# A change to a kernel

A Trainium2 kernel in raw Bass. Each change is traced through the code before it is run; then its result is given, and at the end why.

## The inputs

From the reference program:

~~~python
kernel_name = 'mk_flamingo_gated_d1_seqx_r4_f5b802'
~~~

The reference program's inputs, by name, type and shape:

~~~text
x: float32 [4, 512, 512]
ctx_512: float32 [4, 512, 128]
g_xattn: float32 [1]
g_ffn: float32 [1]
L0_xattn_Wq: float32 [128, 128]
L0_xattn_Wk: float32 [128, 128]
L0_xattn_gamma_raw: float32 []
L0_ffn_gate_w: float32 [8, 512]
L0_ffn_w1: float32 [8, 1024, 512]
L0_ffn_w2: float32 [8, 512, 1024]
L0_ffn_w3: float32 [8, 1024, 512]
~~~

## The kernel

This version passes the check below. Parts that the changes do not touch are left out, as marked.

~~~python
from contextlib import ExitStack
import concourse.bass as bass
from concourse import mybir
F32 = mybir.dt.float32
F32R = mybir.dt.float32r
BF16 = mybir.dt.bfloat16
F16 = mybir.dt.float16
I8 = mybir.dt.int8
I32 = mybir.dt.int32
U32 = mybir.dt.uint32
ALU = mybir.AluOpType
ACT = mybir.ActivationFunctionType
AX = mybir.AxisListType
P = 128
# ... lines 15 to 22 left out
E, I = 8, 1024
DC = D // P
IC = I // P
COLS = 512
PAIR = 2 * TB
PICKS = 2 * PAIR
EARLY, WRITTEN = 1, 2
PER = TOKENS // P + 2 * EARLY
PLACES = E * PER
# ... lines 32 to 34 left out
GROUPS, OPS, OPW = 3, 4, 1024
# ... lines 36 to 49 left out
HUGE = float(2 ** 100)
# ... lines 51 to 54 left out
MOST = 2 * TOKENS // P
BODY_ROWS = 3 * (PER // 2)
NEVER = float(MOST)
FIRST, END, PAIR_TURN, WIDE_AT, THIRD_AT, WIDE_TURN, FRESH_AT, WIDE_SO_FAR, WIDE_IN_ALL = range(9)
ENTRIES, ENTRY_ROW = 9, 12
def build(nc, x, xT, ctxT, wq_rows, wk_rows, gateT, weights, gains, out):
# ... lines 61 to 69 left out
    with stack:
        def sb(name, shape, dt=F32, on=stack):
            return on.enter_context(nc.sbuf_tensor(name, shape, dt))
        def sem(name):
            return stack.enter_context(nc.semaphore(name))
        raw = sb("raw", [P, GROUPS, OPS * OPW])
        w_hi = [sb(f"w{q}_hi", [P, OPS, OPW], F32R) for q in range(2)]
        w_lo = [sb("w0_lo", [P, OPS, OPW], F32R)]
# ... lines 78 to 90 left out
        rows_now = sb("rows_now", [P, 3], I32)
        rows_taken = sb("rows_taken", [P, 3], I32)
        part1 = ExitStack()
        front = sb("front", [P, TILES * N + 4096 + WORK_END], F32, part1)
        S = front[:, 0:TILES * N].rearrange("p (t n) -> p t n", n=N)
# ... lines 96 to 153 left out
        chosen = pick[:, :, :].rearrange("p (i k) e -> p i k e", k=2)
        weighed = rank8[:, :, :].rearrange("p (i k) e -> p i k e", k=2)
        mask = sb("mask", [P, PAIR, E], BF16, part1)
        before = sb("before", [P, 3, E], BF16, part1)
        mask_sum = sb("mask_sum", [P, E], F32, part1)
        region_row = sb("region_row", [P, PAIR, E], F32, part1)
        place_of = weighed
        place_f = sb("place_f", [P, PAIR, 2], F32, part1)
        place_i = sb("place_i", [P, PAIR, 2], I32, part1)
        column_i = sb("column_i", [P, PAIR, 2], I32, part1)
        column = sb("column", [P, 2, PAIR, 2], F32, part1)
        slot = sb("slot", [P, 2, PAIR, 2], F32, part1)
        early_slot = sb("early_slot", [P, PAIR], F32, part1)
        meta = sb("meta", [P, B, TB, ROW - D], F32, part1)
        from_one = sb("from_one", [P, 2 * P], F16, part1)
        columns = sb("columns", [P, PLACES], F16, part1)
        number_h = sb("number_h", [P, TILES], F16, part1)
        number = sb("number", [P, TILES], F32, part1)
        pad_row = sb("pad_row", [P, 3], F32, part1)
# ... lines 173 to 178 stand in the diff
        blk_1 = sb("blk_1", [P, E], F32, part1)
        part1.close()
        xtile = sb("xtile", [P, ROW])
        xT_hi = sb("xT_hi", [P, DC, P], F32R)
        xT_lo = sb("xT_lo", [P, DC, P], F32R)
        act_g = sb("act_g", [P, 2, COLS])
        h = sb("h", [P, 2, COLS])
        hT_hi = sb("hT_hi", [P, 2, COLS], F32R)
        hT_lo = sb("hT_lo", [P, 2, COLS], F32R)
        y = sb("y", [P, D])
        w_hi.append(sb("w2_hi", [P, OPS, OPW], F32R))
        w2_lo = sb("w2_lo", [P, OPS, OPW], F32R)
        w_lo.append(sb("w1_lo", [P, OPS, OPW], F32R))
        w_lo.append(w2_lo)
        x_body = sb("x_body", [P, 3, ROW])
        y_body = sb("y_body", [P, 2, D])
        xT_body_hi = sb("xT_body_hi", [P, DC, WIDE_COLS], F32R)
        xT_body_lo = sb("xT_body_lo", [P, DC, WIDE_COLS], F32R)
        ctx_sb = work[:, 0:2048].rearrange("p (b n) -> p b n", b=B)
# ... lines 198 to 214 left out
        SLOTS = PICKS * P // 2
        in_slot = [r[:, 0:SLOTS].bitcast(F16).rearrange("p (m s) -> p m s", s=P) for r in routing]
        in_column = [r[:, SLOTS:SLOTS + PICKS * PLACES // 2].bitcast(F16).rearrange("p (m c) -> p m c", m=PICKS) for r in routing]
        early_hot = [in_slot[k][:, 0:PAIR, :] for k in (0, 0, 1)]
        squares = [scratch[:, 0:TB * N].rearrange("p (i n) -> p i n", n=N), A[2]]
        turned = [scratch[0:E, TB * N + N * k:TB * N + N * (k + 1)] for k in range(2)] + [S[0:E, 3 * TB + k, :] for k in range(2)]
        table_f = scratch[:, SCRATCH - ENTRIES * E:SCRATCH]
        over_half_f, odd_f, wide, over_half, odd = (scratch[:, SCRATCH - (ENTRIES + k) * E:SCRATCH - (ENTRIES + k - 1) * E] for k in range(1, 6))
        over_half, odd = over_half.bitcast(I32), odd.bitcast(I32)
        body_rows = scratch[:, TB * N:TB * N + E * BODY_ROWS]
        row_shift = scratch[:, TB * N + E * BODY_ROWS:TB * N + E * BODY_ROWS + 3 * PLACES].rearrange("p (j c) -> p j c", j=3)
        by_chunk = [[w[:, :, :].rearrange("p k (c w m) -> p k c w m", c=DC, w=2) for w in ws] for ws in (w_hi[0:2], w_lo[0:2])]
        by_rows = [w[:, :, :].rearrange("p k (c n) -> p k c n", c=DC) for w in (*w_hi[0:2], *w_lo[0:2])]
        raw_by_rows = [raw[:, q, :].rearrange("p (k c n) -> p k c n", k=OPS, c=DC) for q in range(2)]
        h_chunk_hi = hT_hi[:, :, :].rearrange("p s n -> p (s n)")
        h_chunk_lo = hT_lo[:, :, :].rearrange("p s n -> p (s n)")
        y_tiles = [y[:, :], y_body[:, 0, :], y_body[:, 1, :]]
        token_i = meta[:, :, :, TOKEN - D].bitcast(I32)
        even = [S[:, TB * k:TB * (k + 1), :] for k in (0, 1, 2, 1)]
        bank = [stack.enter_context(nc.psum_tensor(f"bank{k}", [P, COLS], F32)) for k in range(8)]
# ... lines 235 to 241 stand in the diff
        scores_ps = [bank[k][:, 128:128 + PAIR * E].rearrange("p (i e) -> p i e", e=E) for k in (7, 5)]
        rank_ps = [bank[k][:, 0:PAIR * E].rearrange("p (i e) -> p i e", e=E) for k in (7, 5)]
        early_ps = bank[7][:, PAIR * E:PAIR * E + 1]
        total_ps = bank[5][:, PAIR * E:PAIR * E + E]
        early_row_ps = bank[7][:, 96:98]
        turned_ps = [bank[k][0:E, :] for k in (4, 6, 4, 6)]
        rows_ps = bank[6][:, 0:PLACES]
        wqk_in, gate_in, gain_in_s = sem("wqk_in"), sem("gate_in"), sem("gain_in_s")
        ctx_in = [sem(f"ctx_in{b}") for b in range(B)]
        x_in = [sem(f"x_in{b}") for b in range(B)]
        xT_in = [sem(f"xT_in{b}") for b in range(B)]
        raw_in = [sem(f"raw_in{q}") for q in range(GROUPS)]
        raw_in_0 = [sem(f"raw_in_0_{q}") for q in range(GROUPS)]
        hi_in = [sem(f"hi_in{q}") for q in range(2)]
        consts = sem("consts")
        wqk_mm, wqk_set = sem("wqk_mm"), sem("wqk_set")
        qk_mm, qk_out, sim_mm, sim_out = sem("qk_mm"), sem("qk_out"), sem("sim_mm"), sem("sim_out")
        sim_moments, sd_set = sem("sim_moments"), sem("sd_set")
# ... lines 260 to 267 left out
        ln1_set, ln2_set, third_added, blank_in = sem("ln1_set"), sem("ln2_set"), sem("third_added"), sem("blank_in")
        sig_set, A_set, AA_mm, x1_set = sem("sig_set"), sem("A_set"), sem("AA_mm"), sem("x1_set")
        x1_stored = [sem(f"x1_stored{b}") for b in range(B)]
        x1_found, meta_found = [sem(f"x1_found{b}") for b in range(B)], [sem(f"meta_found{q}") for q in range(2)]
        scores_mm, meta_set = sem("scores_mm"), sem("meta_set")
        turned_mm, turned_out = sem("turned_mm"), sem("turned_out")
        gate_sums, gate_set, base_mm, base_out, even_out = sem("gate_sums"), sem("gate_set"), sem("base_mm"), sem("base_out"), sem("even_out")
        ones_set, mean_set, spread_set = sem("ones_set"), sem("mean_set"), sem("spread_set")
        lead_set, share_set, mask_set, rank_mm = sem("lead_set"), sem("share_set"), sem("mask_set"), sem("rank_mm")
        place_set, slot_set, column_set, rows_mm = sem("place_set"), sem("slot_set"), sem("column_set"), sem("rows_mm")
        early_hot_set, early_row_mm, early_row_set = sem("early_hot_set"), sem("early_row_mm"), sem("early_row_set")
        table_set, pool_step = sem("table_set"), sem("pool_step")
        hi_set = [sem(f"hi_set{q}") for q in range(GROUPS)]
        lo_set = [sem(f"lo_set{q}") for q in range(GROUPS)]
        xtile_free, y_out = sem("xtile_free"), sem("y_out")
        xtile_in, xn_set, xT_mm, xhi_set, xT_set = sem("xtile_in"), sem("xn_set"), sem("xT_mm"), sem("xhi_set"), sem("xT_set")
        gate_mm, piece_done = [sem("gate_mm0"), sem("gate_mm1")], [sem(f"piece_done{q}") for q in range(GROUPS)]
        silu_set, h_set = [sem("silu_set0"), sem("silu_set1")], [sem("h_set0"), sem("h_set1")]
        hT_mm, hhi_set = [sem("hT_mm0"), sem("hT_mm1")], [sem("hhi_set0"), sem("hhi_set1")]
# ... lines 287 to 293 stand in the diff
        def entries(eng, e, needed=(FIRST,)):
            _, values = nc.values_load_multi_w_load_instructions(table[0:1, bass.ds(e * ENTRY_ROW, ENTRIES)], engines=[eng.engine], min_val=0, max_val=MOST,
                                                                   skip_runtime_bounds_check_because="tabulate() counts bodies, of which there are fewer than MOST")
            bounded = {FIRST: MOST - 1, WIDE_SO_FAR: E}
            return [nc.s_assert_within(v, 0, bounded[k]) if k in needed else v for k, v in enumerate(values)]
        block = stack.enter_context(nc.Block())
        @block.sync
        def _(sp):
            sp.dma_start(wq[:, :], wq_rows).then_inc(wqk_in, 16)
            sp.dma_start(wk[:, :], wk_rows).then_inc(wqk_in, 16)
            for b in range(B):
                sp.dma_start(ctx_sb[:, b, :], ctxT[:, b, :]).then_inc(ctx_in[b], 16)
            sp.dma_start(gate_w[:, :, :], gateT).then_inc(gate_in, 16)
            for b in range(B):
                sp.dma_start(xT_in_raw[b], xT[b]).then_inc(xT_in[b], 16)
            for b in range(B):
                sp.dma_start(xb[:, b, :, :], x_tiles[b]).then_inc(x_in[b], 16)
            sp.dma_start(raw[:, 0, :], w_groups[0, 0]).then_inc(raw_in_0[0], 16)
            sp.wait_ge(consts, 1)
            sp.dma_start(found[P + PAIR * P:P + TOKENS, :].rearrange("(i p) d -> p i d", p=P),
                         pad.unsqueeze(1).to_broadcast([P, PAIR, ROW])).then_inc(blank_in, 16)
            sp.wait_ge(base_mm, B)
            sp.dma_start(raw[:, 1, :], w_groups[0, 1]).then_inc(raw_in_0[1], 16)
            sp.wait_ge(masked_set, TILES)
            sp.wait_ge(spread_x_set, B)
            sp.dma_start(raw[:, 2, :], w_groups[0, 2]).then_inc(raw_in_0[2], 16)
            def store_x1(b):
                sp.wait_ge(x1_set, TB * (b + 1))
                if b >= 2:
                    sp.wait_ge(blank_in, 16)
                sp.dma_start(found_x[b], xb[:, b, :, :]).then_inc(x1_found[b], 16)
                sp.dma_start(out_tiles[b], xb[:, b, :, :]).then_inc(x1_stored[b], 16)
            def store_meta(q):
                sp.wait_ge(meta_set, q + 1)
                sp.dma_start(found_meta[q], meta[:, 2 * q:2 * q + 2, :, :].rearrange("p b i n -> p (b i) n")).then_inc(meta_found[q], 16)
            store_x1(0)
            store_x1(1)
            store_meta(0)
            sp.wait_ge(xtile_in, 16)
            store_x1(2)
            store_x1(3)
            store_meta(1)
            def next_weights(e):
                for q in range(GROUPS):
                    next_weights_of(e, q)
# ... lines 339 to 345 stand in the diff
        def _(pool):
            nc.gpsimd.memset(half_pow[:, :], 0.5)
            nc.gpsimd.memset(rsqrt_pow[:, :], -0.5)
            nc.gpsimd.memset(ident[:, :], 0.0)
            nc.gpsimd.memset(no_shift[:, :], 0)
            nc.gpsimd.memset(upper[:, :], 1.0)
            nc.gpsimd.memset(ones_b[:, :], 1.0)
            nc.gpsimd.memset(ones_f[:, :], 1.0)
            nc.gpsimd.memset(huge[:, :], 0.0)
            nc.gpsimd.memset(minus_huge[:, :], 0.0)
            nc.gpsimd.memset(flag_sum[:, :], 0.0)
            nc.gpsimd.memset(gate_c[:, :, E], 1.0)
            nc.gpsimd.memset(pads, 0.0)
            nc.gpsimd.memset(before[:, 0, :], 0.0)
            nc.gpsimd.memset(ones, 1.0).then_inc(ones_set, 1)
            nc.gpsimd.iota(rank8[:, :, :], [[0, TILES], [1, 8]], 1, 0, allow_small_or_imprecise_dtypes=True)
            nc.gpsimd.iota(expert_no[:, :], [[1, E]], 0, 0, allow_small_or_imprecise_dtypes=True)
            nc.gpsimd.iota(region_row[:, :, :], [[0, PAIR], [REGION, E]], 0, 0, allow_small_or_imprecise_dtypes=True)
            nc.gpsimd.iota(token_i, [[P, TILES]], 0, 1)
# ... lines 365 to 368 left out
            nc.gpsimd.iota(pad_row[:, 0:1], [[0, 1]], 1 - P, 1, allow_small_or_imprecise_dtypes=True)
            nc.gpsimd.iota(pad_row[:, 1:3], [[P, 2]], TOKENS + 1, 1, allow_small_or_imprecise_dtypes=True)
# ... lines 371 to 381 left out
            nc.gpsimd.memset(least[:, 0:1], float(WRITTEN + 2))
# ... lines 383 to 411 left out
            def columns_of(q, picks):
                pool.wait_ge(place_set, q + 1)
                for m in picks:
                    last = nc.gpsimd.tensor_scalar(in_column[q][:, m, :], columns[:, :], column[:, q, m // 2, m % 2:m % 2 + 1], 1.0,
                                                   ALU.is_equal, ALU.mult)
                if m == PICKS - 1:
# ... lines 418 to 439 left out
            gather(rows_now[:, 0:1])
# ... lines 441 to 443 left out
            row_scales(3)
            columns_of(0, range(8, PICKS))
            pool.wait_ge(y_added, 16)
            for b in range(B):
                pool.wait_ge(x1_stored[b], 16)
            def add_y(g):
                pool.wait_ge(y_set, g + 1)
                nc.gpsimd.tensor_tensor(y_row[:, 0:1], token_out[:, 0:1], no_shift[:, 0:1], ALU.add)
                pool.drain()
                nc.gpsimd.indirect_dma_start(
                    out, bass.IndirectOffsetOnAxis(ap=y_row[:, 0:1], axis=0), y[:, :], None,
                    bounds_check=TOKENS + 3 * P - 1, oob_is_err=True, compute_op=ALU.add,
                ).then_inc(y_added, 16)
            def gather_body(n):
                pool.wait_ge(rows_set, n + 1)
                nc.gpsimd.tensor_tensor(rows_taken[:, :], rows_now[:, :], no_shift[:, :], ALU.add)
                pool.drain()
                for j in range(3):
# ... lines 462 to 468 stand in the diff
                    bounds_check=TOKENS + 3 * P - 1, oob_is_err=True, compute_op=ALU.add,
                ).then_inc(added, 16)
            def add_body(n):
                pool.wait_ge(y_set, n)
                nc.gpsimd.tensor_tensor(y_row[:, :], token_out[:, :], no_shift[:, :], ALU.add)
                pool.drain()
                add_tile(0, P, y_added)
                add_tile(1, P, y_added)
            for b in range(2, B):
                pool.wait_ge(x1_found[b], 16)
            pool.wait_ge(meta_found[1], 16)
            pool.wait_ge(xtile_free, 1)
            gather(rows_now[:, 0:1])
            columns_of(1, range(PICKS))
            add_y(0)
            gather_body(0)
            add_y(1)
            pool.wait_ge(table_set, 1)
            with pool.Fori(0, E) as e:
                of = entries(pool, e)
                wide_at = of[WIDE_AT]
                with pool.Fori(of[FIRST], of[END]) as n:
                    nth = pool.snap(n + 1)
                    gather_body(nth)
                    with pool.If(n == 0):
                        pool.nop()
                    with pool.Else():
                        add_body(n + WRITTEN)
                        with pool.If(n == of[THIRD_AT]):
                            add_tile(2, P // 2, third_added)
                        with pool.Else():
                            pool.nop()
                    pool.nop()
            end = pool.value_load(table[0:1, (E - 1) * ENTRY_ROW + END:(E - 1) * ENTRY_ROW + END + 1], min_val=1, max_val=MOST)
            wide_in_all = pool.value_load(table[0:1, E * ENTRY_ROW - ENTRY_ROW + WIDE_IN_ALL:E * ENTRY_ROW - ENTRY_ROW + WIDE_IN_ALL + 1], min_val=0, max_val=E)
            add_body(end + WRITTEN)
            with pool.If(entries(pool, E - 1, ())[WIDE_AT] < MOST):
                add_tile(2, P // 2, third_added)
# ... lines 507 to 513 stand in the diff
            pe.wait_ge(wqk_in, 32)
            nc.tensor.matmul(bank[7][:, 0:P], wq[:, :], wk[:, :], start=True, stop=True).then_inc(wqk_mm, 1)
            def project(b):
                pe.wait_ge(ctx_in[b], 16)
                nc.tensor.matmul(bank[4 + b % 2][:, :], wqk[:, :], ctx_sb[:, b, :], start=True, stop=True).then_inc(qk_mm, 1)
            pe.wait_ge(wqk_set, 1)
            project(0)
            project(1)
            for b in range(B):
                pe.wait_ge(qk_out, b + 1)
                for i in range(TB):
                    if b > 0:
                        pe.wait_ge(sim_out, TB * (b - 1) + i + 1)
                    nc.tensor.matmul(bank[i][:, :], QT[b][:, i * P:(i + 1) * P], ctx_sb[:, b, :], start=True, stop=True).then_inc(sim_mm, 1)
                if b + 2 < B:
                    project(b + 2)
            pe.wait_ge(gate_in, 16)
            pe.wait_ge(ones_set, 1)
            for c in range(DC):
# ... lines 533 to 617 left out
            def all_blocks(q):
                pe.wait_ge(slot_set, q + 1)
                pe.wait_ge(column_set, q + 1)
                for m in range(PICKS):
                    last = nc.tensor.matmul(rows_ps, in_slot[q][:, m, :], in_column[q][:, m, :], start=(q == 0 and m == 0),
                                            stop=(q == 1 and m == PICKS - 1))
                last.then_inc(rows_mm, 1)
# ... lines 625 to 633 left out
            def first_layer(s, which, c):
                into = (GATE if which == 0 else UP)[s]
                last = three(bank[into][:, :].rearrange("p (k m) -> p k m", k=OPS), xT_hi[:, c, :], xT_lo[:, c, :],
# ... lines 637 to 646 left out
            def turn_last():
                half = P // 2
                for c in range(DC):
                    last = nc.tensor.transpose(bank[X_LAST][:, c * half:(c + 1) * half], x_body[0:half, 2, c * P:(c + 1) * P], ident[0:half, 0:half])
# ... lines 651 to 681 left out
            for g in range(WRITTEN):
# ... lines 683 to 700 left out
                    if g == 0:
                        pe.wait_ge(lo_set[1], c + 1)
                    first_layer(1, 0, c)
                if g == 0:
                    early_blocks(2)
                pe.wait_ge(h_set[0], nth)
                transpose_h(0)
                for c in range(2, DC):
                    first_layer(1, 1, c).then_inc(piece_done[1], 1)
                pe.wait_ge(hT_set[0], nth)
                if g == 0:
                    pe.wait_ge(lo_set[2], 1)
                pe.wait_ge(y_out, nth)
                second_layer([0])
                pe.wait_ge(h_set[1], nth)
                if g == 0:
                    pe.wait_ge(place_set, 2)
                transpose_h(1)
# ... lines 719 to 729 stand in the diff
                    second_layer([2 * k, 2 * k + 1]).then_inc(piece_done[2], 1)
            def up_or_gate(k, which, cols):
                s, j = k // OPS, k % OPS
                into = bank[UP_BODY] if which else bank[GATE[k % 2]]
                for c in range(DC):
                    last = three(into[:, 0:cols], by_chunk[0][s][:, j, c, which, :], by_chunk[1][s][:, j, c, which, :],
                                 xT_body_hi[:, c, 0:cols], xT_body_lo[:, c, 0:cols], c == 0, c == DC - 1)
                return last
            def y_of(k, tiles):
                at = k % 3 * WIDE_COLS
                w_cols = slice(k % 2 * COLS, (k % 2 + 1) * COLS)
                for j, (first, rows) in enumerate(tiles):
                    cols = slice(at + first, at + first + rows)
                    last = three(bank[Y_BODY[j]][0:rows, :], h_chunk_hi[:, cols], h_chunk_lo[:, cols], w_hi[2][:, k // 2, w_cols],
                                 w_lo[2][:, k // 2, w_cols], k == 0, k == IC - 1)
                last.then_inc(y_chunk_mm, 1)
            pe.wait_ge(table_set, 1)
            with pe.Fori(0, E) as e:
                split = [pe.snap(e * OPS + j + 1) for j in range(OPS)]
                of = entries(pe, e)
                wide_at = of[WIDE_AT]
                with pe.Fori(of[FIRST], of[END]) as n:
                    nth = pe.snap(n + 1)
                    next_nth = pe.snap(n + 2)
                    y_free = pe.snap(n + WRITTEN + 1)
                    chunk = [pe.snap(n * IC + k + 1) for k in range(IC)]
                    def y_chunk(k, tiles):
                        pe.wait_ge(h_chunk_set, chunk[k])
                        pe.wait_ge(lo_set[2], split[k // 2])
                        if k == 0:
                            pe.wait_ge(y_out, y_free)
                        y_of(k, tiles)
                    def body(cols, tiles):
                        pe.wait_ge(xT_body_set, nth)
                        for k in range(IC):
                            pe.wait_ge(lo_set[k // OPS], split[k % OPS])
                            up_or_gate(k, 0, cols).then_inc(gate_chunk_mm, 1)
                            if k > 0:
                                pe.wait_ge(h_chunk, chunk[k - 1])
# ... lines 769 to 774 stand in the diff
                            if k >= 2:
                                y_chunk(k - 2, tiles)
                        y_chunk(IC - 2, tiles)
                        y_chunk(IC - 1, tiles)
                    with pe.If(n == wide_at):
                        body(WIDE_COLS, WIDE_TILES)
                    with pe.Else():
                        body(PAIR_COLS, PAIR_TILES)
                    pe.nop()
        @block.scalar
        def _(act):
            act.dma_start(gain_in[:, :], gains.partition_broadcast(P)).then_inc(gain_in_s, 16)
            nc.scalar.preload_act_table(ACT.Sigmoid)
            act.wait_ge(gain_in_s, 16)
            nc.scalar.activation(tanh_x, gain_in[:, 0:1], ACT.Tanh)
            nc.scalar.activation(gamma, gain_in[:, 1:2], ACT.Sigmoid)
            nc.scalar.activation(tanh_f, gain_in[:, 2:3], ACT.Tanh).then_inc(gains_act, 1)
            act.wait_ge(wqk_mm, 1)
            nc.scalar.activation(wqk[:, :], bank[7][:, 0:P], ACT.Copy).then_inc(wqk_set, 1)
# ... lines 794 to 904 left out
            act.wait_ge(spread_set, B)
            act.wait_ge(scores_mm, B)
            split_high(2, range(2))
            shares(1)
            nc.scalar.preload_act_table(ACT.Silu)
            split_high(2, range(2, OPS))
            def silu(s, nth):
                act.wait_ge(gate_mm[s], nth)
                nc.scalar.activation(act_g[:, s, :], bank[GATE[s]][:, :], ACT.Silu).then_inc(silu_set[s], 1)
            def h_high(s, nth):
                act.wait_ge(hT_mm[s], nth)
                nc.scalar.activation(hT_hi[:, s, :], bank[H_BANK[s]][:, :], ACT.Copy).then_inc(hhi_set[s], 1)
            for g in range(WRITTEN):
                nth = g + 1
                silu(0, nth)
                silu(1, nth)
                h_high(0, nth)
                h_high(1, nth)
                if g + 1 < WRITTEN:
# ... lines 924 to 934 stand in the diff
            def last_high(nth):
                act.wait_ge(x_last_mm, nth)
                nc.scalar.activation(xT_body_hi[:, :, PAIR_COLS:WIDE_COLS], bank[X_LAST][:, 0:DC * P // 2].rearrange("p (c n) -> p c n", c=DC),
                                     ACT.Copy).then_inc(x_body_hi, 1)
            normal_body(0)
            act.wait_ge(x_body_mm, 1)
            pair_high(0, X_ENTRY)
            pair_high(1, X_ENTRY)
            last_high(1)
            act.wait_ge(table_set, 1)
            with act.Fori(0, E) as e:
                of = entries(act, e)
                arrived = act.snap(e * 16 + 16)
                with act.Fori(of[FIRST], of[END]) as n:
                    nth = act.snap(n + 1)
                    next_nth = act.snap(n + 2)
                    chunk = [act.snap(n * IC + k + 1) for k in range(IC)]
                    def silu_of(k, cols):
                        act.wait_ge(gate_chunk_mm, chunk[k])
# ... lines 954 to 958 left out
                    def fresh_high(k):
                        q, j = k // OPS, k % OPS
# ... lines 961 to 969 left out
                    def body(cols, turn):
                        for k in range(IC - 1):
# ... lines 972 to 975 left out
                            if k == 2:
                                with act.If(n == of[FRESH_AT]):
                                    split_high(1, [OPS - 1])
# ... lines 979 to 986 left out
                        act.wait_ge(x_body_mm, next_nth)
                        act.wait_ge(up_chunk_mm, chunk[IC - 1])
                        pair_high(0, X_BODY)
                        chunk_high(IC - 1, cols)
                        pair_high(1, X_BODY)
                        last_high(next_nth)
# ... lines 993 to 1006 left out
        def _(dve):
# ... lines 1008 to 1037 left out
            def tighten(half, k):
# ... lines 1039 to 1041 left out
                V.tensor_scalar(is_low[:, :, :], counts, float(KTH), None, ALU.is_ge)
                V.tensor_scalar(is_high[:, :, :], counts, float(KTH), None, ALU.is_lt)
# ... lines 1044 to 1095 left out
            V.tensor_scalar(in_window[:, :], high[:, :, 1], float(KTH - WINDOW), None, ALU.is_ge)
# ... lines 1097 to 1116 left out
            V.tensor_scalar(count[:, :], flag_sum[:, :], -1.0, float(KTH), ALU.mult, ALU.add)
            dve.drain()
            V.tensor_scalar(count[:, :].rearrange("p (k t) -> p k t", t=EVERY)[:, :, EVERY - 1],
                            act_sum[:, :].rearrange("p (k t) -> p k t", t=EVERY)[:, :, EVERY - 1], 0.5, float(KTH) - N / 2.0,
                            ALU.mult, ALU.add)
            dve.drain()
            V.tensor_tensor(pick[:, :, :], rank8[:, :, :], count[:, :].unsqueeze(2).to_broadcast([P, TILES, 8]), ALU.is_equal)
# ... lines 1124 to 1173 left out
            def split_low(q, done, steps):
                for j in steps:
                    dve.wait_ge(hi_set[q], done * OPS + j + 1)
# ... lines 1177 to 1188 left out
            def choose(q):
# ... lines 1190 to 1201 left out
                V.tensor_tensor(chosen[:, :, :, :], expert_no[:, :].unsqueeze(1).unsqueeze(1).to_broadcast([P, PAIR, 2, E]), best_f[:, :, :].unsqueeze(3).to_broadcast([P, PAIR, 2, E]), ALU.is_equal)
# ... lines 1203 to 1213 left out
                last.then_inc(lead_set, 1)
            def places(q):
                dve.wait_ge(rank_mm, q + 1)
                V.tensor_tensor(place[:, :, :], rank_ps[q], region_row[:, :, :], ALU.add)
                if q == 1:
                    V.tensor_scalar(blk_f[:, :], total_ps, float(P - 1), None, ALU.add)
                dve.drain()
            def slots_and_columns(q):
                V.tensor_tensor(place_of[:, :, :, :], chosen[:, :, :, :], place[:, :, :].unsqueeze(2).to_broadcast([P, PAIR, 2, E]), ALU.mult)
                dve.drain()
                V.tensor_reduce(place_f[:, :, :], place_of[:, :, :, :], AX.X, ALU.add)
                dve.drain()
                V.tensor_copy(place_i[:, :, :], place_f[:, :, :])
                dve.drain()
                V.tensor_single_scalar(column_i[:, :, :], place_i[:, :, :], 7, ALU.logical_shift_right)
                dve.drain()
                V.tensor_copy(column[:, q, :, :], column_i[:, :, :]).then_inc(place_set, 1)
                dve.drain()
# ... lines 1232 to 1245 stand in the diff
                dve.drain()
                V.tensor_tensor(weighed[:, :, :, :], chosen[:, :, :, :], share[:, :, :].unsqueeze(3).to_broadcast([P, PAIR, 2, E]), ALU.mult)
                dve.drain()
                V.tensor_tensor(meta[:, 2 * q:2 * q + 2, :, 0:E].rearrange("p b i e -> p (b i) e"), weighed[:, :, 0, :], weighed[:, :, 1, :],
                                ALU.add).then_inc(meta_set, 1)
            def early_places():
                V.scalar_tensor_tensor(early_slot[:, :], place[:, :, 0], 1.0, mask[:, :, 0], ALU.add, ALU.mult)
                dve.drain()
            def early_slots(step):
                if step > 0:
                    dve.wait_ge(early_row_mm, step)
                if step == 2:
                    for b in range(2, B):
                        dve.wait_ge(x1_found[b], 16)
                        dve.wait_ge(x1_stored[b], 16)
                    dve.wait_ge(spread_set, B)
                for i in range(PAIR):
                    last = V.tensor_scalar(early_hot[step][:, i, :], from_one[:, 0:P] if step == 0 else from_one[:, P:2 * P],
                                           early_slot[:, i:i + 1], None, ALU.is_equal)
                last.then_inc(early_hot_set, 1)
            def early_rows(k):
                dve.wait_ge(early_row_mm, 1 + 2 * k)
                V.tensor_scalar(early_row[:, :], early_row_ps[:, k:k + 1], 0.0, pad_row[:, 0:1], ALU.is_equal, ALU.mult)
                dve.drain()
                V.scalar_tensor_tensor(rows_now[:, 0:1], early_row_ps[:, k:k + 1], float(P - 1), early_row[:, :],
                                       ALU.add, ALU.add).then_inc((early_row_set, xtile_free)[k], 1)
            def pad_early():
                V.tensor_scalar(padding[:, :], early_ps, -1.0, float(EARLY * P), ALU.mult, ALU.add)
# ... lines 1274 to 1278 left out
            def tabulate():
                first, end, pair_turn, at, third_at, wide_turn, fresh_at, so_far, in_all = (table_f[:, E * k:E * (k + 1)] for k in range(ENTRIES))
# ... lines 1281 to 1306 left out
                V.tensor_scalar(blk_f[:, 0:1], blk_f[:, 0:1], -float(WRITTEN // 2), None, ALU.add)
                dve.drain()
                V.tensor_tensor(so_far, in_all, wide[:, :], ALU.subtract)
                V.tensor_tensor_scan(end, blk_1[:, :], blk_f[:, :], 0.0, ALU.mult, ALU.add)
                dve.drain()
                V.tensor_tensor(first, end, blk_f[:, :], ALU.subtract)
                V.tensor_scalar(odd_f[:, :], end, -1.0, None, ALU.add)
                dve.drain()
                V.scalar_tensor_tensor(pair_turn, wide[:, :], NEVER, odd_f[:, :], ALU.mult, ALU.add)
                V.scalar_tensor_tensor(at, wide[:, :], -NEVER, odd_f[:, :], ALU.mult, ALU.add)
                dve.drain()
                V.scalar_tensor_tensor(third_at[:, 1:E], wide[:, 0:E - 1], -NEVER, first[:, 1:E], ALU.mult, ALU.add)
                V.tensor_copy(fresh_at, first)
                dve.drain()
                V.tensor_scalar(table_f[:, E * WIDE_AT:E * (THIRD_AT + 1)], table_f[:, E * WIDE_AT:E * (THIRD_AT + 1)], NEVER, None, ALU.add)
                dve.drain()
                V.tensor_scalar(table_f[:, E * PAIR_TURN:E * (THIRD_AT + 1)], table_f[:, E * PAIR_TURN:E * (THIRD_AT + 1)], NEVER, None, ALU.min)
                V.memset(fresh_at[:, 0:1], NEVER)
                dve.drain()
                V.tensor_copy(wide_turn, at)
                V.memset(third_at[:, 0:1], NEVER)
                V.memset(pair_turn[:, E - 1:E], NEVER)
                dve.drain()
                V.memset(wide_turn[:, E - 1:E], NEVER)
# ... lines 1331 to 1338 stand in the diff
                dve.drain()
                for j in range(3):
                    most = PER // 2 if j < 2 else PER // 2 - 1
                    tiles = slice(j, j + 2 * most - 1, 2)
                    V.scalar_tensor_tensor(body_rows[:, :].rearrange("p (e n j) -> p e n j", e=E, j=3)[:, :, 0:most, j],
                                           rows_ps.rearrange("p (e t) -> p e t", e=E)[:, :, tiles], float(P - 1),
                                           row_shift[:, j, :].rearrange("p (e t) -> p e t", e=E)[:, :, tiles], ALU.add, ALU.add)
                dve.drain()
            def place_rows(experts):
                for e in experts:
                    skip = 3 * (WRITTEN // 2) if e == 0 else 0
                    at = 0 if e == 0 else dve.value_load(table[0:1, e * ENTRY_ROW + FIRST:e * ENTRY_ROW + FIRST + 1], min_val=1, max_val=MOST)
                    V.tensor_copy(rows_at[:, bass.ds(at * 3, BODY_ROWS - skip)], body_rows[:, e * BODY_ROWS + skip:(e + 1) * BODY_ROWS])
                    dve.drain()
            def next_rows(n):
                V.tensor_copy(rows_now[:, :], rows_at[:, bass.ds(n * 3, 3)]).then_inc(rows_set, 1)
            def x_low(n, of=X_BANK):
                dve.wait_ge(xhi_set, n)
                V.tensor_copy(meta_next[:, :], xtile[:, META:META + E])
# ... lines 1358 to 1364 left out
            def last_low(done):
                dve.wait_ge(x_body_hi, done)
                V.tensor_tensor(xT_body_lo[:, :, PAIR_COLS:WIDE_COLS], bank[X_LAST][:, 0:DC * P // 2].rearrange("p (c n) -> p c n", c=DC),
                                xT_body_hi[:, :, PAIR_COLS:WIDE_COLS].bitcast(F32), ALU.subtract).then_inc(xT_body_set, 1)
            def scale_tile(j):
                rows = WIDE_TILES[j][1]
                V.tensor_scalar(y_tiles[j][0:rows, :], bank[Y_BODY[j]][0:rows, :], weight_body[1][0:rows, j:j + 1], None, ALU.mult)
# ... lines 1372 to 1433 left out
            first_low(1, [0])
            x_low(1, X_FIRST)
            take_meta()
            V.memset(small[:, 5:6], 0.0).then_inc(y_out, 1)
            first_low(1, [1])
            pad_early()
            choose(1)
            leads(1)
            first_low(1, range(2, OPS))
            weights_of(1)
            places(1)
            early_places()
            early_slots(2)
            product(0, 1, OPS)
            early_rows(1)
            split_low(2, 0, [0])
            h_low(0, 1)
            product(1, 1, OPS)
            slots_and_columns(1)
# ... lines 1453 to 1470 stand in the diff
            pair_low(1, 2, X_ENTRY)
            last_low(3)
            scale_y(0, 1, 2 * OPS)
            place_rows(range(2, E))
            with dve.Fori(0, E) as e:
                of = entries(dve, e, (FIRST, WIDE_SO_FAR))
                thirds_before = dve.snap(of[WIDE_SO_FAR] * 16)
                thirds = dve.snap(of[WIDE_SO_FAR] * 16 + 16)
                after = dve.snap(e + 1)
                before_e = dve.snap(e - 1)
                with dve.Fori(of[FIRST], of[END]) as n:
                    chunk = [dve.snap(n * IC + k + 1) for k in range(IC)]
                    x_highs = [dve.snap(n * 3 + k + 4) for k in range(3)]
                    done_before = dve.snap(n * IC)
                    added_before = dve.snap(n * 32 + 16)
                    nth = dve.snap(n + 1)
                    def chunk_product(k, cols):
                        dve.wait_ge(silu_chunk, chunk[k])
                        dve.wait_ge(up_chunk_mm, chunk[k])
                        V.tensor_tensor(h[:, k % 2, 0:cols], bank[UP_BODY][:, 0:cols], act_g[:, k % 2, 0:cols], ALU.mult).then_inc(h_chunk, 1)
# ... lines 1491 to 1495 left out
                    def body(cols, turn):
                        take_body(e)
                        next_rows(nth)
                        for k in range(IC - 1):
# ... lines 1500 to 1512 left out
                            if turn:
                                split_low(k // OPS, e, [k % OPS])
                            if k == 2:
                                with dve.If(n == of[FRESH_AT]):
                                    split_low(1, before_e, [OPS - 1])
# ... lines 1518 to 1523 left out
                        pair_low(0, x_highs[0], X_BODY)
                        chunk_low(IC - 1, cols)
                        pair_low(1, x_highs[1], X_BODY)
# ... lines 1527 to 1540 left out
            end = dve.value_load(table[0:1, (E - 1) * ENTRY_ROW + END:(E - 1) * ENTRY_ROW + END + 1], min_val=1, max_val=MOST)
            of = entries(dve, E - 1, (WIDE_SO_FAR,))
            scale_body(end * IC, end * 32 + 16)
# ... lines 1544 to 1548 left out
def kernel(x, ctx_512, g_xattn, g_ffn, L0_xattn_Wq, L0_xattn_Wk, L0_xattn_gamma_raw, L0_ffn_gate_w,
# ... lines 1550 to 1556 left out
    first = np.stack([w1, w3], axis=0).reshape(2, E, 2, OPS, P, DC, P).transpose(1, 6, 2, 3, 5, 0, 4)
    second = w2.reshape(E, D, IC, P).transpose(0, 3, 2, 1)
    arrays = {
# ... lines 1560 to 1565 left out
        "weights": plain(np.concatenate([first.reshape(E, P, -1), second.reshape(E, P, -1)], axis=2)),
# ... lines 1567 to 1574 left out
~~~

## The check

Each version is built for the chip and then run in the instruction-level simulator with its race detector on. The run must end, and the outputs must be finite and agree with the reference within bounds. A version can fail by a data race, a semaphore race, a deadlock, NaN or inf, wrong values, a read of memory that it has not written, or a refusal by the build. The simulator fills memory that was never written with NaN and refuses most reads of bytes that still belong to an earlier tile.

## Change 1, to the kernel above

~~~diff
--- before.py
+++ after.py
@@ -173,6 +173,7 @@
         padding = sb("padding", [P, 1], F32, part1)
         least = sb("least", [P, E], F32, part1)
         early_row = sb("early_row", [P, 1], F32, part1)
+        entry_shift = sb("entry_shift", [P, 3], F32, part1)
         blk_i = sb("blk_i", [P, E], I32, part1)
         blk_j = sb("blk_j", [P, E], I32, part1)
         blk_f = sb("blk_f", [P, E], F32, part1)
@@ -235,7 +236,7 @@
         GATE, UP, Y_BANK, X_BANK = (0, 2), (1, 3), 7, 6
         H_BANK = (4, 5)
         X_FIRST = 0
-        UP_BODY, Y_BODY, X_BODY, X_ENTRY, X_LAST = 1, (4, 5, 3), (6, 7), (6, 3), 0
+        UP_BODY, Y_BODY, X_BODY, X_ENTRY, X_LAST = 1, (4, 5, 3), (6, 7), (1, 3), 0
         base_ps = bank[7][:, 256:256 + TILES * (E + 1)].rearrange("p (t e) -> p t e", e=E + 1)
         gate_ps = bank[6][:, 64:64 + E]
         settled_ps = bank[6][0:1, 64:65]
@@ -287,7 +288,8 @@
         hT_set = [sem("hT_set0"), sem("hT_set1")]
         y_set, y_added = sem("y_set"), sem("y_added")
         more_pads_in = sem("more_pads_in")
-        rows_set, x_body_in, x_body_set = sem("rows_set"), sem("x_body_in"), sem("x_body_set")
+        rows_set, x_body_set, x_third_set = sem("rows_set"), sem("x_body_set"), sem("x_third_set")
+        x_body_in = [sem(f"x_body_in{j}") for j in range(3)]
         x_body_mm, x_last_mm, x_body_hi, xT_body_set = sem("x_body_mm"), sem("x_last_mm"), sem("x_body_hi"), sem("xT_body_set")
         gate_chunk_mm, up_chunk_mm, y_chunk_mm = sem("gate_chunk_mm"), sem("up_chunk_mm"), sem("y_chunk_mm")
         silu_chunk, h_chunk, h_chunk_high, h_chunk_set = sem("silu_chunk"), sem("h_chunk"), sem("h_chunk_high"), sem("h_chunk_set")
@@ -339,7 +341,7 @@
             def next_weights_of(e, q):
                 sp.wait_ge(lo_set[q], OPS * e + OPS)
                 sp.dma_start(raw[:, q, :], w_groups[bass.ds(e + 1, 1), q, :, :].squeeze(0)).then_inc(raw_in[q], 16)
-            sp.wait_ge(x_body_in, 48)
+            sp.wait_ge(x_body_in[2], 16)
             with sp.Fori(0, E - 1) as e:
                 next_weights(e)
         @block.gpsimd
@@ -462,7 +464,7 @@
                     nc.gpsimd.indirect_dma_start(
                         x_body[:, j, :], None, found, bass.IndirectOffsetOnAxis(ap=rows_taken[:, j:j + 1], axis=0),
                         bounds_check=P + TOKENS + 2 * P - 1, oob_is_err=True,
-                    ).then_inc(x_body_in, 16)
+                    ).then_inc(x_body_in[j], 16)
             def add_tile(j, rows, added):
                 nc.gpsimd.indirect_dma_start(
                     out, bass.IndirectOffsetOnAxis(ap=y_row[0:rows, j:j + 1], axis=0), y_tiles[j][0:rows, :], None,
@@ -507,7 +509,8 @@
             with pool.Else():
                 pool.nop()
             pool.wait_ge(y_added, end * 32 + 48)
-            pool.wait_ge(x_body_in, end * 48 + 48)
+            for j in range(3):
+                pool.wait_ge(x_body_in[j], end * 16 + 16)
             pool.wait_ge(third_added, wide_in_all * 16 + 16)
         @block.tensor
         def _(pe):
@@ -719,11 +722,12 @@
                 second_layer([1]).then_inc(piece_done[2], 1)
                 pe.wait_ge(hT_set[1], nth)
                 for k in range(1, OPS):
-                    if k == OPS - 1 and g + 1 < WRITTEN:
+                    if k == OPS - 2 and g + 1 < WRITTEN:
                         transpose_x(nth + 1)
-                    elif k == OPS - 1:
+                    if k == OPS - 1 and g + 1 == WRITTEN:
                         pe.wait_ge(x_body_set, 1)
                         turn_pair(X_ENTRY)
+                        pe.wait_ge(x_third_set, 1)
                         turn_last()
                     if g == 0:
                         pe.wait_ge(lo_set[2], k + 1)
@@ -769,6 +773,7 @@
                             up_or_gate(k, 1, cols).then_inc(up_chunk_mm, 1)
                             if k == 5:
                                 pe.wait_ge(x_body_set, next_nth)
+                                pe.wait_ge(x_third_set, next_nth)
                                 turn_pair(X_BODY)
                             if k == IC - 1:
                                 turn_last()
@@ -924,11 +929,12 @@
                     normal_x(nth + 1)
                     x_high(nth + 1)
             def normal_body(n):
-                act.wait_ge(x_body_in, n * 48 + 48)
                 for j in range(3):
+                    act.wait_ge(x_body_in[j], n * 16 + 16)
                     last = nc.scalar.activation(x_body[:, j, 0:D], x_body[:, j, 0:D], ACT.Identity, bias=x_body[:, j, SHIFT:SHIFT + 1],
                                                 scale=x_body[:, j, SCALE:SCALE + 1])
-                last.then_inc(x_body_set, 1)
+                    if j > 0:
+                        last.then_inc((x_body_set, x_third_set)[j - 1], 1)
             def pair_high(part, of):
                 nc.scalar.activation(xT_body_hi[:, 2 * part:2 * part + 2, 0:PAIR_COLS],
                                      bank[of[part]][:, :].rearrange("p (c n) -> p c n", c=2), ACT.Copy).then_inc(x_body_hi, 1)
@@ -1232,14 +1238,15 @@
                 V.scalar_tensor_tensor(slot[:, q, :, :], column[:, q, :, :], -float(P), place_f[:, :, :], ALU.mult, ALU.add)
                 dve.drain()
                 V.tensor_scalar(slot[:, q, :, :], slot[:, q, :, :], 1.0, None, ALU.add)
-            def slots(q):
+            def slots(q, picks=range(PICKS)):
                 dve.wait_ge(early_row_mm, 2 + q)
                 dve.drain()
-                for m in range(PICKS):
+                for m in picks:
                     t = PAIR * q + m // 2
                     last = V.tensor_scalar(in_slot[q][:, m, :], from_one[:, 0:P], slot[:, q, m // 2, m % 2:m % 2 + 1], number[:, t:t + 1],
                                            ALU.is_equal, ALU.mult)
-                last.then_inc(slot_set, 1)
+                if m == PICKS - 1:
+                    last.then_inc(slot_set, 1)
             def weights_of(q):
                 dve.wait_ge(share_set, q + 1)
                 V.tensor_scalar(share[:, :, :], share[:, :, :], tanh_f, None, ALU.mult)
@@ -1331,8 +1338,13 @@
                 dve.drain()
                 V.tensor_copy(table[0:1, :].rearrange("p (e k) -> p k e", k=ENTRY_ROW)[:, 0:ENTRIES, :], table_f[0:1, :].rearrange("p (k e) -> p k e", k=ENTRIES)).then_inc(table_set, 1)
                 dve.wait_ge(table_set, 1)
+            def entry_rows():
+                first = rows_ps[:, WRITTEN:WRITTEN + 3]
+                dve.wait_ge(rows_mm, 2)
+                V.scalar_tensor_tensor(entry_shift[:, :], first, 0.0, pad_row[:, :], ALU.is_equal, ALU.mult)
+                dve.drain()
+                V.scalar_tensor_tensor(rows_now[:, :], first, float(P - 1), entry_shift[:, :], ALU.add, ALU.add).then_inc(rows_set, 1)
             def order_rows():
-                dve.wait_ge(rows_mm, 2)
                 for j in range(3):
                     V.tensor_scalar(row_shift[:, j, :], rows_ps, 0.0, pad_row[:, j:j + 1], ALU.is_equal, ALU.mult)
                 V.memset(body_rows[:, :], 0.0)
@@ -1453,18 +1465,19 @@
             split_low(2, 0, [1])
             h_low(1, 1)
             split_low(2, 0, range(2, OPS))
+            slots(0, range(PICKS // 2))
             x_low(2)
-            slots(0)
+            slots(0, range(PICKS // 2, PICKS))
             scale_y(0, 0, OPS)
             take_meta()
             slots(1)
             product(0, 2, 2 * OPS)
-            order_rows()
-            place_rows([0])
-            next_rows(0)
+            entry_rows()
             h_low(0, 2)
             product(1, 2, 2 * OPS)
             h_low(1, 2)
+            order_rows()
+            place_rows([0])
             tabulate()
             place_rows([1])
             pair_low(0, 1, X_ENTRY)
~~~

### Trace

1. The hunks in diff order.
   - `entry_shift` [P,3] F32 is added in `part1`, ahead of `blk_i`.
   - `X_ENTRY` goes from banks (6,3) to (1,3).
   - `x_body_in` becomes three semaphores, and `x_third_set` is new.
   - SP waits on `x_body_in[2]` at 16.
   - Each gather of `gather_body` increments its own semaphore.
   - Pool's final wait is split in three.
   - PE does `transpose_x(2)` at k=2 rather than 3. At entry the third tile waits on `x_third_set`, and the body waits on both semaphores at k=5.
   - `normal_body` waits per tile, then increments `x_body_set` at j=1 and `x_third_set` at j=2.
   - `slots` takes a range of picks.
   - `entry_rows` is new, and `order_rows` loses its `rows_mm` wait.
   - The DVE order changes: half of `slots(0)` precedes `x_low(2)`, `entry_rows` replaces `next_rows(0)`, and `order_rows` with `place_rows([0])` follows `h_low(1, 2)`.

2. Counts of `x_body_in[j]`. `gather_body(n)` adds 16 to each, so gather 0 gives 16 and gather 1 gives 32. `normal_body(n)` waits for n*16+16: 16 at n=0, 32 at n=1. The last gather is number `end`, so the total is end*16+16, which is Pool's final wait. Could gather n+1 fill the wait of gather n? It needs `rows_set` n+2, from `next_rows` in body n. At entry that follows `last_low(3)`, which waits on ACT copies of PE transposes made after all three waits. No increments mix. SP's 16 on `[2]` can be met only by gather 0's third tile. `next_weights_of` has its own `lo_set` wait for `raw`, so SP does not depend on tiles 0 and 1.

3. `x_body_set` and `x_third_set`. `normal_body(0)` gives each 1, and `normal_body(nth)` gives nth+1. PE waits for 1 at entry and `next_nth` = n+2 at k=5. With n=0 that is 2, supplied by `normal_body(1)`. The increment at j=1 also covers tile 0, because ScalarE is strict FIFO. `turn_last` at entry follows the `x_third_set` wait; in the body it comes at k=7, after the wait at k=5.

4. Is bank 1 free when `turn_pair(X_ENTRY)` writes it? Bank 1 is `UP[0]`, read by `product(0, 2, 2 * OPS)`; bank 3 is `UP[1]`, read by `product(1, 2, ...)`. In trip g=1 PE passes `pe.wait_ge(h_set[0], nth)` and `pe.wait_ge(h_set[1], nth)` with nth=2 before the k loop, so both readers are done. The turn writes at k=3 in the same trip.

5. Is bank 1 drained before `UP_BODY` = 1 is written? The first body starts with `pe.wait_ge(xT_body_set, nth)`, nth=1. The increment is in `last_low`, behind `pair_low(0, 1, X_ENTRY)` and `pair_low(1, 2, X_ENTRY)` on VectorE's FIFO. `last_low(3)` waits `x_body_hi` 3, so both `pair_high` reads are complete. Bank 3 as `Y_BODY[2]` is written later still.

6. Bank 6 holds `rows_ps`, now read later by `order_rows`. Which PE writes to bank 6 follow? `transpose_x(2)` belongs to g=0, and `x_low(2)` finishes before the last half of `slots(0)` raises `slot_set`, which gates `all_blocks(0)`. The entry turn no longer uses bank 6. `X_BODY` = (6,7) comes after `pe.wait_ge(table_set, 1)`, and `tabulate` runs after `order_rows` on DVE. The late read is therefore ordered.

7. The removed `rows_mm` wait: `entry_rows` has `dve.wait_ge(rows_mm, 2)` earlier on the same queue, so `order_rows` still follows it.

8. Values of `entry_rows`. PER is 16+2 = 18, BODY_ROWS 27, and skip for expert 0 is 3*(2//2) = 3. The old `next_rows(0)` therefore took body_rows entry n=1, j=0..2, whose tiles are j+2n = 2, 3, 4. The new code takes `rows_ps[:, WRITTEN:WRITTEN + 3]`, columns 2, 3, 4. The old shift for tile j is (row == 0) * `pad_row[:, j]`; the new one multiplies by `pad_row[:, :]` elementwise, so column j gets the same number. Both add P-1 = 127. Each instruction has one PSUM input and one SBUF input, the legal limit, and a drain stands between producer and consumer of `entry_shift`. The I32 output matches `early_rows`.

9. `rows_now` WAR: the second early gather uses `rows_now[:, 0:1]`. `entry_rows` comes after `x_low(2)`, which waits on `xhi_set` 2 and hence on that gather's data. `next_rows(1)` comes after body 0's data has landed, so `rows_taken` was already copied. `rows_set` becomes 1 for `gather_body(0)`, as its wait asks.

10. `part1` memory is reused by `x_body` and the later tensors. Gather 0 may now land while `order_rows` reads `pad_row` and writes `row_shift` and `body_rows`. Could those bytes lie under `x_body` or `xT_body_*`? `body_rows` is read by `place_rows(range(2,E))` after the entry pairs, and `table_f` and `blk_f` are used in `tabulate` after gather 0 even in the old order, so they lie clear. `row_shift` sits in `scratch` directly after `body_rows` and before `table_f`; the reused block of about 20 KB does not fit in a gap like that by any printed size, though SCRATCH is left out. `pad_row` lies about 160 bytes below `blk_i`, past `columns` and `number`. Its exact address depends on left-out sizes; a boundary of the reused block would have to fall within those bytes. `entry_shift` adds 12 bytes there and is dead once `rows_now` is written, before gather 0.

11. `slots` halves. PICKS = 16, so the first call does m=0..7 without an increment, and the second does 8..15 and raises `slot_set` to 1. `slots(1)` runs 0..15 and gives 2. The early writes to `in_slot[0]` overlay `early_hot` steps 0 and 1; the wait `early_row_mm` >= 2 says PE has read both. Step 2 uses `in_slot[1]`.

12. `transpose_x(2)` one step earlier. Does a cycle appear? It needs the x tile from Pool's second gather, released by `early_rows(1)`, which is before `split_low(2, 0, [0])` on DVE, and by the stores behind `meta_set` 2. None of these needs PE beyond `early_blocks(2)`, and `normal_x(2)`, behind `h_high(1, 1)` on ScalarE, needs only PE work that comes before the k loop. Bank 6 is not read by any printed DVE line between the old and new place: `h_low(1,1)` reads bank 5. The open group accumulates in bank 7, whose zero region is separate (the Trainium skill's PSUM page makes it one bank).

13. Entry chain for deadlock: `entry_rows`, gather 0, `normal_body(0)`, PE turns at k=3, `pair_high`, `pair_low`. `entry_rows` needs `rows_mm` 2, after `slots(1)`. Pool's `add_y(0)` needs only `y_set` 1 from `scale_y(0, 0, OPS)`, earlier on DVE. No return edge exists.

14. Weighing: every count, bank reuse and index closes. The riskiest new access is the entry transpose into bank 1, closed by the `h_set` waits before and by `xT_body_set` after. The residue is the address of `pad_row` under a landing gather, where no printed line shows an overlap. The forecast is a pass.

Verdict before the run: it passes the check (chance of passing: 84 in 100).

### Result

The version passed the check.

## Why change 1 passed

A near version failed with a data race:

~~~text
PsumBankConflict: PSUM bank conflict (core 0): PE WRITE(bank6) and the earlier DVE READ(bank6) both use PSUM bank 6, partitions 0-31, and nothing orders them: the earlier instruction is DVE instruction #392 and engine PE is only synchronized with DVE instructions through #389.
Prior Instruction I-3235 : DVE TensorScalarPtr out=[dt.float32@scratch_set+2552:[[3072, 128], [1, 144]]] in=[dt.float32@bank6_set:[[512, 128], [1, 144]], 0, dt.float32@pad_row_set+2:[[3, 128], [1, 1]]] op0=AluOpType.is_equal reverse0=False op1=AluOpType.mult reverse1=False apply_transpose=False is_tensor_scalar_addr=False is_scalar_tensor_tensor=False is_tensor_tensor_scan=False negate_second_output=False 
[cut]
~~~

From that version to this one:

~~~diff
--- before.py
+++ after.py
@@ -237,5 +237,5 @@
         H_BANK = (4, 5)
         X_FIRST = 0
-        UP_BODY, Y_BODY, X_BODY, X_ENTRY, X_LAST = 1, (4, 5, 3), (6, 7), (6, 3), 0
+        UP_BODY, Y_BODY, X_BODY, X_ENTRY, X_LAST = 1, (4, 5, 3), (6, 7), (1, 3), 0
         base_ps = bank[7][:, 256:256 + TILES * (E + 1)].rearrange("p (t e) -> p t e", e=E + 1)
         gate_ps = bank[6][:, 64:64 + E]
~~~

The place where it could most easily break is `rows_ps` in bank 6. The change lets `entry_rows()` raise `rows_set` before `order_rows()` reads `rows_ps`. In the old order `next_rows(0)` stood after `order_rows()`, so gather 0, `x_body_set` and the PE turn all followed those reads. Now the turn can run while `order_rows()` still reads.

The near version kept `X_ENTRY` at (6, 3). Its message names a PE write to bank 6 against a DVE read by TensorScalarPtr with `pad_row` offset 2. That is the j=2 trip of `V.tensor_scalar(row_shift[:, j, :], rows_ps, ...)`, instruction #392, while PE is ordered with DVE only through #389; likely that is `h_low(1, 2)`, just before the three trips.

This version's `X_ENTRY` is (1, 3). Bank 1 was read as `UP[0]`, and PE passes `pe.wait_ge(h_set[0], nth)` and the `h_set[1]` wait before the turn. The next printed PE write to bank 6 after that is `X_BODY`, behind `pe.wait_ge(table_set, 1)`, and `tabulate()` follows `order_rows()`.

The deciding rule, that two engines on one PSUM bank and quadrant need an order, comes from the message and agrees with the Trainium skill's PSUM page.

On a chip. No chip run of this version is shown, and a pass in the simulator leaves that open.

The trace in hindsight. Steps 4 and 6 decided it: step 6 saw that `order_rows()` now reads bank 6 late and that "The entry turn no longer uses bank 6", and step 4 closed bank 1 with the `h_set` waits.



Step 4 rests on the body of `product`, step 12 on that of `transpose_x`, and step 13 on that of `scale_y`, all left out. Step 10 guessed sizes for the reused memory; the message places the j=2 part of `row_shift` at `scratch` offset 2552 of 3072, but not the later tensors. The pass settles step 10's doubt over `pad_row` and `scratch`, and step 12's over a cycle, for the simulator only.

To carry over. When a signal is raised before a later read on the same engine, list the PSUM banks that the read uses, and check that nothing released by the earlier signal on another engine reads or writes one of them without being ordered after the read.
